# A change to a kernel

A Trainium2 kernel in raw Bass. Each change is traced through the code before it is run; then its result is given, and at the end why.

## The inputs

From the reference program:

~~~python
kernel_name = 'mk_vit_tower_d2_tok_img256_r4_cf2a62'
~~~

The reference program's inputs, by name, type and shape:

~~~text
x: float32 [4, 64, 64, 64]
L0_tok_qkv_w: float32 [192, 64]
L0_tok_qkv_b: float32 [192]
L0_tok_proj_w: float32 [64, 64]
L0_tok_proj_b: float32 [64]
L0_attn_W_qkv: float32 [192, 64]
L0_attn_W_proj: float32 [64, 64]
L0_attn_b_proj: float32 [64]
L0_attn_temperature: float32 [1]
L0_ffn_route_id: int32 [64]
L0_ffn_Wi: float32 [128, 64]
L0_ffn_bi: float32 [128]
L0_ffn_Wr: float32 [2, 16, 128, 128]
L0_ffn_br: float32 [2, 16, 128]
L0_ffn_Ws: float32 [2, 1, 128, 128]
L0_ffn_bs: float32 [2, 1, 128]
L0_ffn_Wo: float32 [64, 128]
L0_ffn_bo: float32 [64]
L1_attn_Wqkv: float32 [64, 192]
L1_attn_bqkv: float32 [192]
L1_ffn_weight: float32 [1, 8, 64, 64]
L1_ffn_proj_w: float32 [8, 64]
L1_ffn_proj_b: float32 [8]
L1_ffn_scale: float32 [1, 1, 64]
~~~

## The kernel

This version passes the check below. Parts that the changes do not touch are left out, as marked.

~~~python
from contextlib import ExitStack
import numpy as np
import concourse.bass as bass
from concourse import mybir
F32 = mybir.dt.float32
BF16 = mybir.dt.bfloat16
I32 = mybir.dt.int32
ALU = mybir.AluOpType
ACT = mybir.ActivationFunctionType
AX = mybir.AxisListType
P = 128
B, H, W, C = 4, 64, 64, 64
NH, HD = 8, 8
TOK = B * H * W
TILES = TOK // P
WIN = 8
QP = 4
NQ = QP * QP
HALF = 3
KS = QP + 2 * HALF
NKL = KS * KS
NKT = WIN * WIN
NC = W // QP
GUARD = 16
EDGES = GUARD + HALF * W
# ... lines 26 to 32 left out
NG = 8
# ... lines 34 to 44 left out
def shape_tables():
# ... lines 46 to 48 left out
    half = HD // 2
# ... lines 50 to 59 left out
    own = (np.arange(P)[:, None] == np.arange(P)[None, :] + 2 * HD) & (use < 2)[None, :]
# ... lines 61 to 80 left out
    t["edge"] = np.tile(edge.reshape(STRIPS, 2, 8, NKL)[:, :, :, order].reshape(STRIPS, 2, 8 * NKL), (B, 1, 1))
    far = np.abs(np.arange(KS)[:, None] - HALF - np.arange(QP)[None, :]) > HALF
    mask = np.zeros((2, C, NH, QP, QP), np.float32)
# ... lines 84 to 87 left out
    mask = mask.reshape(P, P)
    t["m_init"], t["q_rows"] = np.ascontiguousarray(mask.T), -mask
    i = np.arange(P, dtype=np.float64)
    t["decay"] = np.where(i[None, :] >= i[:, None], ALPHA ** -(i[:, None] + 1), 0.0).astype(np.float32)
# ... lines 92 to 102 stand in the diff
    t["decay_k"] = (ALPHA ** (P - 1 - i))[:, None].astype(np.float32)
    return t
def build(nc, a, out):
    ctx = ExitStack()
    with ctx:
        def sb(name, shape, dt=F32):
            return ctx.enter_context(nc.sbuf_tensor(name, shape, dt))
        def sem(name):
            return ctx.enter_context(nc.semaphore(name))
        bank = {n: ctx.enter_context(nc.psum_tensor("ps_" + n, [P, 512], F32)) for n in ("T", "J1", "AV", "OT")}
# ... lines 113 to 127 left out
        w_i, b_i = sb("w_i", [P, HID]), sb("b_i", [P, 1])
        experts = sb("experts", [P, NLAY, NEXP + 1, HID + 1])
        shared = sb("shared", [P, NLAY, HID + 1])
# ... lines 131 to 137 stand in the diff
        route_i, route_f, route_ok, route_x = sb("route_i", [1, 64], I32), sb("route_f", [1, 64]), sb("route_ok", [1, 64]), sb("route_x", [1, 64], I32)
        minus_half = sb("minus_half", [P, 4])
        zeros = sb("zeros", [C, 4 * C])
        xT = sb("xT", [P, 2, 512])
        t_cos, t_sin, rot = sb("t_cos", [P, 512]), sb("t_sin", [P, 512]), sb("rot", [P, 2, 512])
        prob1, rec1, aT1 = sb("prob1", [P, 4, 512]), sb("rec1", [P, 256]), sb("aT1", [P, 512])
        top1, top1_T = sb("top1", [P, 4, 32]), sb("top1_T", [P, P], BF16)
        tile_a, tile_b = sb("tile_a", [P, 2, 1024]), sb("tile_b", [P, 2, 1024])
        q_block, v_patch = tile_a, tile_b[0:NKL, :, :].rearrange("k a (p c) -> k a p c", c=C)
        key_st, key_patch, key_rows = sb("key_st", [P, KS * W + 8]), sb("key_patch", [P, 2, 8 * NKL]), sb("key_rows", [P, 2, 8 * NKL])
# ... lines 148 to 151 left out
        xn, minus_mean, shift = sb("xn", [P, 2, C]), sb("minus_mean", [P, 2]), sb("shift_pre", [P, 2])
        xnp = sb("xnp", [P, 2, 256])
        kpad, q_sb, v_sb = sb("kpad", [C, 2, QP * W]), sb("q_sb", [P, 2, 256]), sb("v_sb", [P, 2, 2, C])
        xfgT, xrT = sb("xfgT", [P, 256]), sb("xrT", [P, 256])
        ln_sb = {}
        for n, t in (("pre", 2), ("ffn", 2), ("ret", 2), ("bin", 2)):
            ln_sb[n] = (sb("stats_" + n, [P, t, 6]), sb("mv_" + n, [P, t, 2]), sb("veps_" + n, [P, t]), sb("rstd_" + n, [P, t]))
        xn_fg, xn_r = sb("xn_fg", [P, 2, P]), sb("xn_r", [P, 2, P])
        keep = sb("keep", [P, 2, NSTRIP])
        hidT = sb("hidT", [P, 3, 256])
        w_exp = sb("w_exp", [P, NLAY, HID + 1])
        ud3, kd3, v3, sd3 = sb("ud3", [P, 256]), sb("kd3", [P, 2, P]), sb("v3", [P, 2, C]), sb("sd3", [P, 2, P])
        state = sb("state", [P, 4, C])
        xs = sb("xs", [P, 256], BF16)
# ... lines 166 to 178 stand in the diff
        s_shared = sem("shared_expert_made")
        s_qk = sem("query_key_product")
        s_const = sem("constants_made")
# ... lines 182 to 184 left out
        s_placed = sem("gate_weights_placed")
        s_gate_w = sem("gate_weights_in")
        s_clear = sem("gate_rows_cleared")
        s_bias = sem("window_bias")
        def named(prefix, *names):
            return {n: sem(prefix + "_" + n) for n in names}
        def times(count, most=None):
            if isinstance(count, int):
                return max(min(count, most) if most else count, 0) + 1
            return count + 1
        s_settled = sem("settled")
        def settle(eng):
            eng.sem_inc(s_settled, 1)
        T1 = named("tok", "x_in0", "x_in1", "qk_ps", "rope_mul", "rope", "k_ps", "k_sb", "v_ps", "v_sb", "max_ps", "max_done", "top_ps", "top_sb",
                   "scores", "exp_done", "av_done", "rec_done", "attn_out", "proj", "h_done")
        T2 = named("loc", "q_in", "k_in", "edge_in0", "edge_in1", "v_in0", "v_in1", "q_block", "k_patch", "max_ps", "max_done", "maxT", "negmax",
                   "scores", "exp_done", "av_done", "rec_done", "attn_out", "proj", "h_done")
        L = named("pre", "stats", "mv", "veps", "rstd", "minus_mean", "shift", "xn", "xT_ps", "xT_sb", "kq_ps", "v_ps", "k_sb", "q_sb", "v_sb", "stored0", "stored1",
# ... lines 203 to 209 stand in the diff
            return count + 1 + CREDIT
        s_tok = [bank["S0"], bank["S1"], bank["J2"], bank["MX"]]
        k_tok = [tile_a[:, par, :].rearrange("k (w n) -> k w n", w=WIN) for par in range(2)]
        v_tok = [tile_b[:, par, :].rearrange("k (p s h e) -> k p s h e", p=4, s=2, h=4) for par in range(2)]
# ... lines 214 to 216 left out
        def rows_of(x):
            return slice(C * x, C * (x + 1))
# ... lines 219 to 221 left out
        def inside(i):
            return i if not isinstance(i, int) or 0 <= i < NSTRIP else None
# ... lines 224 to 253 left out
        def pairs(eng, part, end=1):
# ... lines 255 to 268 left out
        def value_rows(i, group):
            first, n = ((0, QP), (1, 3), (NC - 1, 3))[group]
            src = v_d[bass.ds(i * (QP * W) + GUARD + first, NC), :]
            return bass.AP(src.tensor, src.offset, [[W * C, KS], [NC * C, n], [1, NC * C]])
        def value_keys(par, group):
            at, n = ((0, QP), (QP * KS, 3), (7 * KS, 3))[group]
            return v_patch[at:at + KS * n, par, :, :].rearrange("k a c -> k (a c)")
        block = ctx.enter_context(nc.Block())
        @block.sync
        def _(sp):
# ... lines 279 to 281 left out
            later = [(q_mask[:, :], a["q_mask"]), (ones_h[:, :, :], a["ones_h"]), (q_rows[:, :], a["q_rows"]), (m_sb[:, :], a["m_init"]),
                     (decay[:, :], a["decay"]), (decay_q[:, :], a["decay_q"]), (key_rows[:, 0, :], a["key_rows"]),
                     (key_rows[:, 1, :], a["key_rows"]), (decay_k[:, :], a["decay_k"]), (w_kq2[:, :], a["w_kq2"]), (w_v2[:, :], a["w_v2"]),
# ... lines 285 to 291 stand in the diff
            def x_in(i, par):
                sp.wait_ge(T1["v_ps"], times(i - 1))
                sp.dma_start(xT[:, par, :], a["x"][bass.ds(i, 1), :, :].rearrange("a r n -> (a r) n")).then_inc(T1["x_in%d" % par], 16)
            for signal in T1.values():
                sp.sem_inc(signal, 1)
            x_in(0, 0)
            for dst, src in loads:
                sp.dma_start(dst, src).then_inc(s_w, 16)
            for n, (dst, src) in enumerate(later):
                sp.dma_start(dst, src).then_inc(s_later, 16)
                if n % 8 == 7 and n < 24:
                    x_in(n // 8 + 1, (n // 8 + 1) % 2)
            with sp.Fori(2, NT // 2) as j:
                x_in(j * 2, 0)
                x_in(j * 2 + 1, 1)
            sp.wait_ge(s_const, NCONST)
            for at in (0, FLAT - EDGES):
                sp.dma_start(k_d[:, at:at + EDGES], zeros[:, 0:EDGES]).then_inc(L["padded"], 16)
                sp.dma_start(v_d[at:at + EDGES, :].rearrange("n c -> (n c)").rearrange("(p n) -> p n", p=C), zeros[:, 0:EDGES]).then_inc(L["padded"], 16)
            def store_rows(m, par):
                at = bass.ds(m * (QP * W) + EDGES, QP * W)
                sp.wait_ge(L["k_sb"], times(m + 1))
                settle(sp)
                sp.dma_start(k_d[:, at], kpad[:, par, :]).then_inc(L["stored%d" % par], 16)
                sp.wait_ge(L["q_sb"], times(m + 1))
                settle(sp)
                sp.dma_start(q_d[bass.ds(m, 1), :, :].rearrange("t (x c) n -> c (t x) n", c=C),
                             q_sb[C:P, par, :].rearrange("c (a n) -> c a n", n=P)).then_inc(L["stored%d" % par], 16)
                sp.wait_ge(L["v_sb"], times(m + 1))
                settle(sp)
                sp.dma_start(v_d[at, :].rearrange("(p t) c -> p (t c)", t=2), v_sb[:, par, :, :].rearrange("p t c -> p (t c)")).then_inc(L["stored%d" % par], 16)
            def stored(pair, par):
                sp.wait_ge(L["stored%d" % par], times((pair + 1) * 48))
            def keys_in(i):
# ... lines 326 to 331 left out
                sp.dma_start(q_st[:, :], q_d[bass.ds(i, 1), :, :].rearrange("a r n -> (a r) n")).then_inc(T2["q_in"], 16)
            def edge_in(i, par):
                sp.wait_ge(T2["scores"], credited((i - 1) * 2))
                settle(sp)
                sp.dma_start(key_rows[EDGE[0]:C + EDGE[1] + 1, par, :], a["edge"][bass.ds(i, 1), :, :].rearrange("a x n -> (a x) n")).then_inc(T2["edge_in%d" % par], 16)
# ... lines 337 to 357 left out
            def weights_in(i):
                sp.wait_ge(FF["hid_sb"], times(i * 3))
                settle(sp)
                e = sp.value_load(route_x[0:1, bass.ds(i, 1)], min_val=0, max_val=NEXP)
                sp.dma_start(w_exp[:, :, :], experts[:, :, bass.ds(e, 1), :].rearrange("p l a n -> p l (a n)")).then_inc(FF["w_in"], 16)
            def store(i):
                sp.wait_ge(BN["y"], times(i + 1))
                settle(sp)
# ... lines 366 to 375 stand in the diff
                p, g = inside(j - 7), inside(j - 4)
                if p is not None:
                    store(p)
                if g is not None:
# ... lines 380 to 385 stand in the diff
        def _(gp):
            fills = [(tile_b[:, :, :], 0.0), (top1[:, :, :], 0.0), (ones_32[:, :, :], 0.0),
                     (ones_32[0:C, 0, 0:HD], 1.0), (ones_32[0:C, 1, HD:2 * HD], 1.0), (ones_32[C:P, 0, 2 * HD:3 * HD], 1.0),
                     (ones_32[C:P, 1, 3 * HD:4 * HD], 1.0), (experts[:, :, NEXP:NEXP + 1, :], 0.0), (xnp[:, :, :], 0.0), (xn_fg[:, :, :], 0.0),
                     (xn_r[:, :, :], 0.0), (xn_r[:, :, C:C + 1], 1.0), (kd3[:, :, :], 0.0), (minus_half[:, :], -0.5), (zeros[:, :], 0.0),
                     (kpad[:, :, :], 0.0), (state[:, :, :], 0.0), (w_parts[:, :, :, :, :], 0.0)]
# ... lines 392 to 395 left out
            for n, (dst, value) in enumerate(fills):
                if n:
                    gp.wait_ge(s_const, n)
                gp.memset(dst, value).then_inc(s_const, 1)
            gp.wait_ge(s_const, NCONST)
            def tok_turned(i, par):
# ... lines 402 to 404 left out
                gp.tensor_tensor(rot[:, par, :], t_cos[:, :], t_sin[:, :], ALU.add).then_inc(T1["rope"], 1)
# ... lines 406 to 408 left out
            gp.tensor_tensor(shared[:, :, 0:HID], shared[:, :, 0:HID],
                             ident[:, :].rearrange("p (a n) -> p a n", a=1).broadcast_to((P, NLAY, P)), ALU.add).then_inc(s_shared, 1)
            gp.wait_ge(s_shared, 1)
            for l in range(NLAY):
# ... lines 413 to 415 left out
                gp.tensor_tensor(experts[:, l, :, :], experts[:, l, :, :],
                                 shared[:, l, :].rearrange("p (a n) -> p a n", a=1).broadcast_to((P, NEXP + 1, HID + 1)), ALU.add).then_inc(s_prep, 1)
# ... lines 418 to 426 left out
            def inv_std(name, q, i):
                _, _, veps, rstd = ln_sb[name]
                gp.wait_ge(q["veps"], times(i + 1))
                gp.tensor_tensor(rstd[:, :], veps[:, :], minus_half[:, 0:veps.shape[1]], ALU.pow).then_inc(q["rstd"], 1)
            def pre_std(m):
                gp.wait_ge(L["xn"], times(m * 2))
                inv_std("pre", L, m)
                _, _, _, rstd = ln_sb["pre"]
# ... lines 435 to 441 left out
            def bias_rows(m):
                gp.wait_ge(L["xn"], times((m + 1) * 2))
                settle(gp)
                gp.tensor_tensor(h[:, bass.ds(m * 2, 2), :], h[:, bass.ds(m * 2, 2), :],
                                 bias2[:, :].rearrange("p (a c) -> p a c", a=1).broadcast_to((P, 2, C)), ALU.add).then_inc(L["biased"], 1)
            def strip_patches(i, par):
# ... lines 448 to 450 left out
                gp.tensor_tensor(q_block[:, par, :].rearrange("c (p h q) -> c p h q", h=NH, q=NQ),
                                 q_st[:, :].rearrange("c (p a q) -> c p a q", a=1, q=NQ).broadcast_to((P, 8, NH, NQ)),
                                 q_mask[:, :].rearrange("c (a h e) -> c a h e", a=1, e=1).broadcast_to((P, 8, NH, NQ)),
                                 ALU.mult).then_inc(T2["q_block"], 1)
# ... lines 455 to 466 left out
            def strip(j, par):
# ... lines 468 to 473 left out
                    strip_patches(i + 2, par)
                if not isinstance(m, int) or m < NS:
# ... lines 476 to 485 stand in the diff
                    inv_std("bin", BN, b)
                if e is not None:
                    inv_std("ffn", FF, e)
                    gp.wait_ge(FF["xn"], times((e + 1) * 2))
                    settle(gp)
                    gp.tensor_tensor(h[:, bass.ds(e * 2, 2), :], h[:, bass.ds(e * 2, 2), :],
                                     b_o[:, :].rearrange("p (a c) -> p a c", a=1).broadcast_to((P, 2, C)), ALU.add).then_inc(FF["biased"], 1)
# ... lines 493 to 496 left out
        def _(pe):
# ... lines 498 to 504 left out
            pe.matmul(bank["AV"][:, 0:C], b_v1[:, :], w_p1[:, :], start=True, stop=True).then_inc(s_bias, 1)
            pe.wait_ge(s_bias, 2)
            def tok_qk(i, pair, par):
                pe.wait_ge(T1["x_in%d" % par], times((pair + 1) * 16))
# ... lines 509 to 513 left out
            def tok_keys(i, par):
                pe.wait_ge(T1["rope"], times(i + 1))
                settle(pe)
                for half, name in enumerate(("T", "J1")):
                    at = slice(256 * half, 256 * (half + 1))
                    pe.matmul(bank[name][:, at], key_shift[:, :], rot[:, par, at], start=True, stop=True).then_inc(T1["k_ps"], 1)
            def tok_v(i, par):
# ... lines 521 to 523 left out
                for p in range(4):
                    for ab in range(2):
                        for e in range(2):
                            at = 256 + (p * 2 + ab) * 32
# ... lines 528 to 547 left out
            def tok_scores(i, par):
                pe.wait_ge(T1["top_sb"], times(i + 1))
                settle(pe)
                for p in range(4):
# ... lines 552 to 554 left out
                    for ab in range(2):
                        at = slice((p * 2 + ab) * NKT, (p * 2 + ab + 1) * NKT)
# ... lines 557 to 560 left out
            def tok_values(i, par):
# ... lines 562 to 569 left out
                for p in range(4):
                    for ab in range(2):
                        for j in range(4):
                            at = slice((p * 2 + ab) * NKT, (p * 2 + ab + 1) * NKT)
# ... lines 574 to 576 left out
            def tok_project(i):
# ... lines 578 to 581 left out
                for y in range(4):
                    for y2 in range(2):
                        for ab in range(2):
                            at = 32 * (2 * y2 + ab)
# ... lines 586 to 636 left out
            def peak(j, par, g):
# ... lines 638 to 647 left out
                for u in range(4):
                    for x in range(2):
                        at = 4 * g + u
# ... lines 651 to 658 left out
            def scores(j, par, g):
# ... lines 660 to 664 left out
                for u in range(4):
                    for x in range(2):
                        at = 4 * g + u
                        pe.matmul(s_loc[x][0:NKL, u * P:(u + 1) * P], top_half(key_rows[rows_of(x), par, at * NKL:(at + 1) * NKL]), mT[rows_of(x), par, :],
                                  start=True, stop=False)
                    for x in range(2):
                        at = 4 * g + u
# ... lines 672 to 674 left out
            def values(j, par, g):
# ... lines 676 to 684 left out
                for hd in range(4):
                    for x in range(2):
                        for e in range(2):
                            m = slice(32 * (2 * x + e), 32 * (2 * x + e + 1))
                            at = prob1[0:NKL, 2 * g + x, :].rearrange("k (p h r c) -> k h p r c", p=4, h=NH, r=QP)[:, 4 * e + hd, :, :, :]
                            pe.matmul(sums[m, 4 * g:4 * g + 4, :, :], ones_h[0:NKL, hd, :], at, start=hd == 0, stop=hd == 3)
                for u in range(4):
                    for x in range(2):
                        for e in range(2):
                            m = slice(32 * (2 * x + e), 32 * (2 * x + e + 1))
                            at = prob1[0:NKL, 2 * g + x, u * P + C * e:u * P + C * (e + 1)].rearrange("k (a r c) -> k a r c", a=4, r=QP)
                            mm = pe.matmul(attn[m, 4 * g + u, :, :, :], v_patch[:, par, 8 * x + 4 * g + u, 32 * e:32 * (e + 1)], at, start=True, stop=True)
                mm.then_inc(T2["av_done"], 1)
            def project(i, taken):
# ... lines 699 to 703 left out
                for t in range(2):
                    for a4 in range(4):
                        for r in (2 * t, 2 * t + 1):
                            for x in range(2):
                                at = C * (r % 2) + 32 * x
# ... lines 709 to 743 left out
            pe.matmul(bank["AV"][:, C:C + P], w_qT[:, :], w_kT[:, :], start=True, stop=True).then_inc(s_qk, 1)
            def strips(j, par):
                f, r, g, n, q, p = (inside(j - k) for k in (1, 2, 4, 5, 6, 7))
                turns = min(max(j, 0), NSTRIP + 3) if isinstance(j, int) else j
# ... lines 748 to 757 stand in the diff
                        pe.wait_ge(BN["clip"], times(q + 1))
                    else:
                        pe.wait_ge(BN["sign"], times(q * 7 + (k if k else 1)))
                def reduce(q, pair):
                    if pair == 0:
                        signed(q, 0)
# ... lines 764 to 772 stand in the diff
                        pe.wait_ge(BN["xg"], times(2))
                    else:
                        signed(q - 1, 7)
# ... lines 776 to 778 left out
                if f is not None or g is not None:
                    if f is not None:
                        pe.wait_ge(FF["xn"], times((f + 1) * 2))
                    if g is not None:
                        pe.wait_ge(BN["xn"], times((g + 1) * 2))
                        pe.wait_ge(BN["gates"], times(g))
                    if p is not None:
                        pe.wait_ge(BN["ys"], times(p))
# ... lines 787 to 797 left out
                if f is not None or g is not None:
# ... lines 799 to 801 left out
                    if g is not None:
                        pe.wait_ge(BN["xs"], times(g + 1))
# ... lines 804 to 806 left out
                    if g is not None:
                        pe.matmul(bank["T"][:, 0:256], w_gate[C:P, :], xfgT[C:P, :], start=True, stop=True).then_inc(BN["g_ps"], 1)
                if q is not None:
                    pe.wait_ge(BN["ysum"], times(q))
                    reduce(q, 0)
                if r is not None:
                    pe.wait_ge(RT["xn"], times((r + 1) * 2))
# ... lines 814 to 835 left out
                if p is not None:
                    pe.wait_ge(BN["ysum"], times(p + 1))
                    pe.wait_ge(BN["ys"], times(p))
                    pe.wait_ge(FF["xT_sb"], times(turns))
                    if g is not None:
# ... lines 841 to 847 stand in the diff
                    weights(5, par, unit(5, par))
                    reduce(q, 1)
                if f is not None:
# ... lines 851 to 853 left out
                if g is not None:
                    if q is not None:
                        signed(q, 4)
                    pe.wait_ge(BN["xs"], times(g + 1))
                    if isinstance(g, int) and g == 0:
                        pe.wait_ge(s_placed, 3)
# ... lines 860 to 862 left out
                    mm.then_inc(BN["x_ps"], 1)
# ... lines 864 to 883 left out
                if g is not None:
                    pe.wait_ge(BN["xg"], times(g + 1))
# ... lines 886 to 892 left out
                        pe.matmul(bank["OT"][:, 256 + t * C:256 + (t + 1) * C], sd3[:, t, :], v3[:, t, :], start=True, stop=False)
                        mm = pe.matmul(bank["OT"][:, 256 + t * C:256 + (t + 1) * C], ud3[:, t * P:(t + 1) * P], state[:, 2 * par + t, :], start=False, stop=True)
                    mm.then_inc(RT["out_ps"], 1)
# ... lines 896 to 903 stand in the diff
                    weights(0, 1 - par, ring(8, par))
            staggered(pe, strips)
        @block.scalar
        def _(act):
# ... lines 908 to 910 left out
            def tok_v(i, par):
                act.wait_ge(T1["v_ps"], times(i + 1))
                act.wait_ge(T1["av_done"], times(i - 1))
                for ab in range(2):
                    for e in range(2):
                        at = HD * (2 * e + ab)
                        act.activation(v_tok[par][rows_of(e), :, ab, :, at:at + HD],
                                       bank["OT"][rows_of(e), 256:512].rearrange("k (p s h d) -> k p s h d", p=4, s=2, d=HD)[:, :, ab, :, :], ACT.Copy).then_inc(T1["v_sb"], 1)
            def tok(j, par):
# ... lines 920 to 922 left out
                act.activation(top1_T[:, :], s_tok[3][:, 0:P], ACT.Copy, scale=-1.0).then_inc(T1["top_sb"], 1)
# ... lines 924 to 934 left out
            def pre_norm(m):
                _, mv, _, rstd = ln_sb["pre"]
# ... lines 937 to 1008 left out
            def strips(j, par):
                f, r, g, q, p = (inside(j - k) for k in (1, 2, 4, 6, 7))
                def sign(k):
                    act.wait_ge(BN["w_ps"], times(q * 8 + k + 1))
                    act.wait_ge(BN["y_part"], times(q * 4 + k // 2 - 1))
                    act.activation(sgn[:, k % 4, :], unit(k, par)[:, :], ACT.Sign).then_inc(BN["sign"], 1)
                if q is not None:
                    sign(0)
# ... lines 1017 to 1023 stand in the diff
                if g is not None:
                    act.wait_ge(BN["x_ps"], times(g))
                    act.activation(xs[:, :], bank["T"][:, 0:256], ACT.Sign).then_inc(BN["xs"], 1)
                if q is not None:
                    sign(2)
# ... lines 1029 to 1031 left out
                if r is not None:
                    act.wait_ge(RT["xT_ps"], times(r + 1))
                    act.activation(xrT[:, :], bank["OT"][:, 0:256], ACT.Copy).then_inc(RT["xT_sb"], 1)
                if q is not None:
                    sign(3)
# ... lines 1037 to 1041 left out
                if r is not None:
                    act.wait_ge(RT["ud"], times(r + 1))
                    act.activation(v3[:, :, :], bank["OT"][:, 256:384].rearrange("p (t c) -> p t c", t=2), ACT.Copy).then_inc(RT["v"], 1)
# ... lines 1045 to 1054 left out
        def _(dve):
            def moments(name, q, i, src):
                stats, mv, veps, _ = ln_sb[name]
# ... lines 1058 to 1065 left out
                dve.tensor_scalar(veps[:, :], mv[:, :, 1], EPS, None, ALU.add).then_inc(q["veps"], 1)
            def normalize(name, q, i, src, dst, turned, count):
                _, mv, _, rstd = ln_sb[name]
# ... lines 1069 to 1075 left out
                    dve.tensor_scalar(d, s, mv[:, t, 0:1], rstd[:, t:t + 1], ALU.subtract, ALU.mult).then_inc(q["xn"], 1)
# ... lines 1077 to 1083 left out
            dve.tensor_copy(bias1[:, :], bank["AV"][:, 0:C]).then_inc(s_bias, 1)
# ... lines 1085 to 1099 left out
                dve.scalar_tensor_tensor(out=t_cos[:, :], in0=bank["T"][:, :], scalar=b_qk[:, 0:1], in1=cos[:, :], op0=ALU.add, op1=ALU.mult).then_inc(T1["rope_mul"], 1)
# ... lines 1101 to 1169 left out
                dve.tensor_tensor(aT1[:, :].rearrange("m (a n) -> m a n", a=4), bank["AV"][:, :].rearrange("m (a n) -> m a n", a=4),
                                  rec2[:, :].rearrange("m (a n) -> m a n", a=1).broadcast_to((P, 4, P)), ALU.mult).then_inc(T2["attn_out"], 1)
# ... lines 1172 to 1204 left out
            def add_rows(i, ps, q):
                dve.tensor_tensor(rows(i * 2, 2), bank[ps][:, 0:128].rearrange("p (t c) -> p t c", t=2), rows(i * 2, 2), ALU.add).then_inc(q["h_done"], 1)
            def gate_weights(j):
                if j == 0:
                    dve.tensor_copy(spread[:, :], spread_f[:, :]).then_inc(s_placed, 1)
                    dve.tensor_copy(lane_sum[:, 0, :], lane_sum_f[:, :]).then_inc(s_placed, 1)
                    dve.tensor_scalar(lane_sum[:, 1, :], lane_sum_f[:, :], 1.0 / TINY, None, ALU.mult).then_inc(s_placed, 1)
                    dve.tensor_copy(half_sum[:, :], half_sum_f[:, :]).then_inc(s_qk, 1)
                    dve.wait_ge(s_qk, 2)
                    dve.tensor_copy(w_qk3[:, :], bank["AV"][:, C:C + P]).then_inc(s_qk, 1)
                    dve.wait_ge(s_gate_w, 16)
                    dve.tensor_copy(w_high, w_bin).then_inc(s_placed, 1)
                    dve.wait_ge(s_placed, 4)
                    dve.tensor_tensor(w_rest, w_bin, w_high, ALU.subtract).then_inc(s_placed, 1)
# ... lines 1219 to 1235 stand in the diff
                if q is not None:
                    dve.wait_ge(BN["w_ps"], times(q * 8 + 2))
                    dve.wait_ge(BN["y_part"], times(q * 4 - 1))
                    dve.tensor_scalar(sgn[:, 1, :], unit(1, par)[:, :], -TINY, TINY, ALU.max, ALU.min).then_inc(BN["clip"], 1)
                if r is not None:
                    normalize("ret", RT, r, row(r * 2), lambda t: xn_r[:, t, 0:C], RT["xT_ps"], r)
                    dve.wait_ge(RT["s_ps"], times(r))
                    dve.wait_ge(RT["xn"], times((r + 1) * 2))
                    dve.tensor_scalar(kd3[:, 0, 0:C + 1], xn_r[:, 0, 0:C + 1], decay_k[:, :], None, ALU.mult).then_inc(RT["kd"], 1)
                    dve.tensor_scalar(kd3[:, 1, 0:C + 1], xn_r[:, 1, 0:C + 1], decay_k[:, :], keep[:, 0, bass.ds(r, 1)], ALU.mult, ALU.mult).then_inc(RT["kd"], 1)
                if b is not None:
                    dve.wait_ge(RT["out_ps"], times(b + 1))
                    dve.tensor_tensor(rows(b * 2, 2), bank["OT"][:, 256:384].rearrange("p (t c) -> p t c", t=2), rows(b * 2, 2), ALU.add).then_inc(RT["h_done"], 1)
                if g is not None:
                    dve.wait_ge(BN["g_ps"], times(g + 1))
                    dve.wait_ge(BN["xg"], times(g))
                    dve.tensor_scalar(gates[:, :], bank["T"][:, 0:256], b_gate[:, 0:1], 0.0, ALU.add, ALU.is_gt).then_inc(BN["gates"], 1)
# ... lines 1253 to 1258 left out
                if r is not None:
                    dve.wait_ge(RT["uv_ps"], times(r + 1))
                    dve.tensor_tensor(ud3[:, :], bank["OT"][:, 0:256], decay_q[:, :], ALU.mult).then_inc(RT["ud"], 1)
                if p is not None:
                    dve.wait_ge(BN["y_ps"], times(p + 1))
                    dve.wait_ge(BN["y"], times(p))
                    dve.tensor_tensor(ys[:, :, :], bank["T"][:, 256:256 + 2 * C].rearrange("p (t c) -> p t c", t=2),
                                      scale_bc[:, :].rearrange("p (a c) -> p a c", a=1).broadcast_to((P, 2, C)), ALU.mult).then_inc(BN["ys"], 1)
                if e is not None:
                    normalize("ffn", FF, e, row(e * 2), lambda t: xn_fg[:, t, 0:C], FF["xT_ps"], turns)
                if b is not None:
                    normalize("bin", BN, b, row(b * 2), lambda t: xn_fg[:, t, C:P], FF["xT_ps"], turns)
# ... lines 1271 to 1277 stand in the diff
                    dve.wait_ge(BN["ys"], times(p + 1))
                    dve.wait_ge(BN["stored"], times(p * 16))
                    dve.tensor_tensor(yo[:, :, :], ys[:, :, :], rows(p * 2, 2), ALU.add).then_inc(BN["y"], 1)
                if r is not None:
                    dve.wait_ge(RT["s_ps"], times(r + 1))
                    dve.wait_ge(RT["state"], times(r * 2))
                    dve.scalar_tensor_tensor(out=state[:, 2 * par + 1, :], in0=state[:, 2 * par, :], scalar=float(ALPHA ** P),
                                             in1=bank["OT"][:, 384:384 + C], op0=ALU.mult, op1=ALU.add).then_inc(RT["state"], 1)
                    dve.tensor_tensor(sd3[:, :, :], bank["OT"][:, 0:256].rearrange("p (t n) -> p t n", t=2),
                                      decay[:, :].rearrange("p (a n) -> p a n", a=1).broadcast_to((P, 2, P)), ALU.mult).then_inc(RT["sd"], 1)
                    dve.wait_ge(RT["state"], times(r * 2 + 1))
                    settle(dve)
                    dve.scalar_tensor_tensor(out=state[:, (2 * par + 2) % 4, :], in0=state[:, 2 * par + 1, :], scalar=keep[:, 1, bass.ds(r, 1)],
                                             in1=bank["OT"][:, 384 + C:512], op0=ALU.mult, op1=ALU.add).then_inc(RT["state"], 1)
                if f is not None:
# ... lines 1293 to 1295 left out
                    dve.tensor_tensor(rows(f * 2, 2), bank["J1"][:, 0:128].rearrange("p (t c) -> p t c", t=2), rows(f * 2, 2), ALU.add).then_inc(FF["h_done"], 1)
# ... lines 1297 to 1303 left out
NSTRIP = TOK // 256
# ... lines 1305 to 1307 left out
def kernel(x, L0_tok_qkv_w, L0_tok_qkv_b, L0_tok_proj_w, L0_tok_proj_b, L0_attn_W_qkv, L0_attn_W_proj, L0_attn_b_proj,
# ... lines 1309 to 1313 left out
    arr = {k: v for k, v in shape_tables().items()}
    arr["x"] = np.tile(n(x).reshape(TOK // 512, WIN, W // WIN, WIN, C).transpose(0, 4, 2, 1, 3).reshape(TOK // 512, C, WIN * W), (1, 2, 1))
# ... lines 1316 to 1320 left out
    arr["w_v1"] = np.tile(w[2 * C:].T, (2, 1))
# ... lines 1322 to 1328 left out
    arr["w_kq2"], arr["w_v2"] = np.concatenate([w[C:2 * C], w[:C]]).T, w[2 * C:].T
    part = (np.arange(C) // HD % 4)[:, None, None] == np.arange(4)[None, :, None]
    arr["w_p2"] = np.tile(np.where(part, n(L0_attn_W_proj).T[:, None, :], np.float32(0.0)), (2, 1, 1))
    arr["b_p2"] = n(L0_attn_b_proj).reshape(1, C)
    arr["temp"] = n(L0_attn_temperature).reshape(1, 1)
    arr["w_i"], arr["b_i"] = n(L0_ffn_Wi).T, n(L0_ffn_bi).reshape(HID, 1)
    wr, br, ws, bs = n(L0_ffn_Wr), n(L0_ffn_br), n(L0_ffn_Ws), n(L0_ffn_bs)
    arr["experts"] = np.concatenate([wr.transpose(3, 0, 1, 2), br.transpose(2, 0, 1)[..., None]], 3)
    arr["shared"] = np.concatenate([ws[:, 0].transpose(2, 0, 1), bs[:, 0].T[..., None]], 2)
    arr["w_o"], arr["b_o"] = n(L0_ffn_Wo).T, n(L0_ffn_bo).reshape(1, C)
    arr["route"] = n(L0_ffn_route_id).reshape(1, -1)
    w, b = n(L1_attn_Wqkv), n(L1_attn_bqkv)
    arr["w_qT"], arr["w_kT"] = (np.pad(_with_bias(w[:, at:at + C], b[at:at + C]).T, ((0, 0), (0, P - C - 1))) for at in (0, C))
# ... lines 1342 to 1348 stand in the diff
    for k in ("w_p1", "b_v1", "w_kq2", "w_v2", "w_i", "w_qT", "w_kT", "w_v3"):
        arr[k] = np.pad(arr[k], ((0, P - arr[k].shape[0]), (0, 0)))
    for k, v in arr.items():
        v = np.ascontiguousarray(v)
        arrays["in_" + k] = v
        aps[k] = nc.dram_tensor("in_" + k, v.shape, mybir.dt.from_np(v.dtype), kind="ExternalInput").ap()
    o = nc.dram_tensor("out_0", (B, H * W, C), F32, kind="ExternalOutput").ap()
    build(nc, aps, o)
    return _run(nc, [arrays], core_ids=[0]).results[0]["out_0"]
~~~

## The check

Each version is built for the chip and then run in the instruction-level simulator with its race detector on. The run must end, and the outputs must be finite and agree with the reference within bounds. A version can fail by a data race, a semaphore race, a deadlock, NaN or inf, wrong values, a read of memory that it has not written, or a refusal by the build. The simulator fills memory that was never written with NaN and refuses most reads of bytes that still belong to an earlier tile.

## Change 1, to the kernel above

~~~diff
--- before.py
+++ after.py
@@ -92,11 +92,11 @@
     t["decay_q"] = np.tile((ALPHA ** (i + 1) / np.sqrt(C))[None, :], (P, 2)).astype(np.float32)
     keep = (np.arange(TOK // 256) % STRIPS != STRIPS - 1).astype(np.float32)
     t["keep"] = np.repeat(np.stack([keep, keep * np.float32(ALPHA ** P)])[None], P, 0)
-    group, lane, gate = np.arange(P) // 32, np.arange(P) % 32 // NG, np.arange(P) % NG
-    t["lane_mask"] = (lane[:, None] == np.arange(4)[None, :]).astype(np.float32)
+    half, part, lane = np.arange(P) // 64, np.arange(P) % 64 // 16, np.arange(P) % 16 // NG
+    t["part_mask"] = ((part[:, None, None] == np.arange(3)[None, :, None]) & (lane[:, None, None] == np.arange(2)[None, None, :])).astype(np.float32).reshape(P, 6)
     spread = np.zeros((P, 4, P), np.float32)
     for n in range(4):
-        spread[C + 16 * n + 4 * group + lane, n, np.arange(P)] = 1
+        spread[C + 32 * half + 2 * (4 * part + n) + lane, n, np.arange(P)] = 1
     t["spread"] = spread.reshape(P, 4 * P)
     t["half_sum"] = (np.arange(P)[:, None] % C == np.arange(C)[None, :]).astype(np.float32)
     t["lane_sum"] = (np.arange(P)[:, None] % 32 == np.arange(32)[None, :]).astype(np.float32)
@@ -131,7 +131,7 @@
         w_o, b_o = sb("w_o", [P, C]), sb("b_o", [P, C])
         w_qT, w_kT, w_qk3, w_v3 = sb("w_qT", [P, P]), sb("w_kT", [P, P]), sb("w_qk3", [P, P]), sb("w_v3", [P, C])
         w_gate, b_gate = sb("w_gate", [P, P]), sb("b_gate", [P, 1])
-        w_parts, lane_mask = sb("w_parts", [P, 16, 2, 4, 32], BF16), sb("lane_mask", [P, 4])
+        w_parts, part_mask = sb("w_parts", [P, 16, 2, 2, 32], BF16), sb("part_mask", [P, 6])
         spread_f, spread = sb("spread_f", [P, 4 * P]), sb("spread", [P, 4 * P], BF16)
         lane_sum_f, lane_sum = sb("lane_sum_f", [P, 32]), sb("lane_sum", [P, 2, 32], BF16)
         half_sum_f, half_sum, scale_bc = sb("half_sum_f", [P, C]), sb("half_sum", [P, C], BF16), sb("scale_bc", [P, C])
@@ -166,13 +166,13 @@
         gates, xg = sb("gates", [P, 256]), sb("xg", [P, 1024], BF16)
         sgn = prob1[:, :, :].bitcast(BF16)
         x_parts = [tile_a[:, :, :].rearrange("p a n -> p (a n)").bitcast(BF16), tile_b[:, :, :].rearrange("p a n -> p (a n)").bitcast(BF16)]
-        PARTS = 96
-        w_bin, w_rest = key_patch[0:PARTS, :, :].rearrange("p a n -> p (a n)")[:, 0:1024], key_rows[0:PARTS, :, :].rearrange("p a n -> p (a n)")[:, 0:1024]
-        w_high, w_mid, w_sel = rot[0:PARTS, 0, :].bitcast(BF16), rot[0:PARTS, 1, :].bitcast(BF16), q_sb[0:PARTS, :, :].rearrange("p a n -> p (a n)").bitcast(BF16)
-        ysum, ys, yo = sb("ysum", [P, 256], BF16), sb("ys", [P, 2, C]), sb("yo", [P, 2, C])
+        w_bin, w_rest = key_patch[:, :, :].rearrange("p a n -> p (a n)")[:, 0:1024], key_rows[:, :, :].rearrange("p a n -> p (a n)")[:, 0:1024]
+        w_high, w_mid, w_low = rot[:, 0, :].bitcast(BF16), rot[:, 1, :].bitcast(BF16), q_sb[:, :, :].rearrange("p a n -> p (a n)").bitcast(BF16)
+        ysum, ys, yo = sb("ysum", [P, 512], BF16), sb("ys", [P, 2, C]), sb("yo", [P, 2, C])
         k_d = nc.dram_tensor("k_d", (C, FLAT), F32, kind="Internal").ap()
         v_d = nc.dram_tensor("v_d", (FLAT, C), F32, kind="Internal").ap()
         q_d = nc.dram_tensor("q_d", (NSTRIP, P, P), F32, kind="Internal").ap()
+        x_d = nc.dram_tensor("x_d", (NSTRIP, 2, 16, 4, 1024), BF16, kind="Internal").ap()
         o_v = out.rearrange("b (t p) c -> p (b t) c", p=P)
         s_w = sem("weights_loaded")
         s_later = sem("later_weights_loaded")
@@ -203,7 +203,7 @@
                   "padded", "biased")
         FF = named("ffn", "stats", "mv", "veps", "rstd", "xn", "xT_ps", "xT_sb", "w_in", "hid_ps", "hid_sb", "biased", "out_ps", "h_done")
         RT = named("ret", "stats", "mv", "veps", "rstd", "xn", "xT_ps", "xT_sb", "uv_ps", "ud", "v", "kd", "s_ps", "sd", "state", "out_ps", "h_done")
-        BN = named("bin", "stats", "mv", "veps", "rstd", "xn", "xs", "g_ps", "gates", "x_ps", "xg", "x_in", "w_ps", "sign", "clip",
+        BN = named("bin", "stats", "mv", "veps", "rstd", "xn", "xs", "g_ps", "gates", "x_ps", "xg", "x_out", "x_in", "w_ps", "sign", "clip",
                    "y_part", "ysum", "y_ps", "ys", "y", "stored")
         CREDIT = 4
         def credited(count):
@@ -285,7 +285,7 @@
                      (w_p2[:, :, :], a["w_p2"]), (bias2[:, :], a["b_p2"].broadcast_to((P, C))), (temp[:, :], a["temp"].broadcast_to((P, 1))),
                      (w_i[:, :], a["w_i"]), (b_i[:, :], a["b_i"]), (shared[:, :, :], a["shared"]), (w_o[:, :], a["w_o"]),
                      (b_o[:, :], a["b_o"].broadcast_to((P, C))), (w_qT[:, :], a["w_qT"]), (w_kT[:, :], a["w_kT"]), (w_v3[:, :], a["w_v3"]),
-                     (w_gate[:, :], a["w_gate"]), (b_gate[:, :], a["b_gate"]), (lane_mask[:, :], a["lane_mask"]), (spread_f[:, :], a["spread"]),
+                     (w_gate[:, :], a["w_gate"]), (b_gate[:, :], a["b_gate"]), (part_mask[:, :], a["part_mask"]), (spread_f[:, :], a["spread"]),
                      (lane_sum_f[:, :], a["lane_sum"]), (half_sum_f[:, :], a["half_sum"]), (scale_bc[:, :], a["scale"].broadcast_to((P, C))), (route_i[:, :], a["route"]), (keep[:, :, :], a["keep"]),
                      (experts[:, :, 0:NEXP, :], a["experts"])]
             assert len(loads) == NFIRST and len(later) == NLATER
@@ -366,10 +366,15 @@
                 sp.dma_start(o_v[:, bass.ds(i * 2, 2), :], yo[:, :, :]).then_inc(BN["stored"], 16)
             def spread_in(g, par):
                 sp.wait_ge(BN["xg"], times(g + 1))
+                for half in range(2):
+                    sp.dma_start(x_d[bass.ds(g, 1), half, :, :, :].rearrange("a l g n -> g (a l) n"), xg[rows_of(half), :]).then_inc(BN["x_out"], 16)
                 sp.wait_ge(BN["w_ps"], times((g - 1) * 8))
-                for part in range(3):
-                    for n in range(4):
-                        sp.dma_start(x_parts[par][32 * part:32 * (part + 1), 1024 * n:1024 * (n + 1)], xg[32 * n:32 * (n + 1), :]).then_inc(BN["x_in"], 16)
+                sp.wait_ge(BN["x_out"], times((g + 1) * 32))
+                settle(sp)
+                for half in range(2):
+                    src = x_d[bass.ds(g, 1), half, :, :, :].rearrange("a l g n -> (a l) (g n)")
+                    src = bass.AP(src.tensor, src.offset, [[0, 3], [4096, 16], [1, 4096]])
+                    sp.dma_start(x_parts[par][C * half:C * half + 48, :], src).then_inc(BN["x_in"], 16)
             def strips(j, par):
                 if not isinstance(j, int) or j < NS:
                     weights_in(j)
@@ -380,6 +385,7 @@
                     spread_in(g, par)
             sp.wait_ge(T2["h_done"], times(NS))
             sp.dma_start(w_bin, a["w_bin"]).then_inc(s_gate_w, 16)
+            sp.wait_ge(s_clear, 4)
             staggered(sp, strips)
             sp.wait_ge(BN["stored"], times(16 * NS))
         @block.gpsimd
@@ -476,10 +482,11 @@
                     bias_rows(m)
             strips_ahead(gp, front, strip)
             gp.wait_ge(T2["h_done"], times(NS))
-            gp.memset(tile_a[PARTS:P, :, :], 0.0).then_inc(s_clear, 1)
-            gp.wait_ge(s_clear, 1)
-            gp.memset(tile_b[PARTS:P, :, :], 0.0).then_inc(s_clear, 1)
-            gp.wait_ge(s_clear, 2)
+            for n, (tile, at) in enumerate(((tile_a, 32), (tile_a, 96), (tile_b, 32), (tile_b, 96))):
+                if n:
+                    gp.wait_ge(s_clear, n)
+                gp.memset(tile[at:at + 32, :, :], 0.0).then_inc(s_clear, 1)
+            gp.wait_ge(s_clear, 4)
             def strips(j, par):
                 e, f, b = (inside(j - k) for k in (0, 1, 3))
                 if b is not None:
@@ -748,10 +755,12 @@
                 def weights(k, half, d):
                     settle(pe)
                     for oh in range(2):
-                        for a in range(2):
-                            at = (2 * (k % 2) + a) * 4 + k // 2
-                            mm = pe.matmul(d[:, a * 512 + oh * 256:a * 512 + (oh + 1) * 256], w_parts[:, at, oh, :, :].rearrange("r i o -> r (i o)"),
-                                           x_parts[half][:, at * 256:(at + 1) * 256], start=True, stop=True)
+                        for lanes in range(2):
+                            for x in range(2):
+                                at = 2 * k + lanes
+                                mm = pe.matmul(d[rows_of(lanes), x * 512 + oh * 256:x * 512 + (oh + 1) * 256],
+                                               w_parts[rows_of(x), at, oh, :, :].rearrange("r i o -> r (i o)"),
+                                               x_parts[half][rows_of(x), at * 256:(at + 1) * 256], start=True, stop=True)
                     mm.then_inc(BN["w_ps"], 1)
                 def signed(q, k):
                     if k == 1:
@@ -764,9 +773,10 @@
                     signed(q, 2 * pair + 1)
                     settle(pe)
                     for k in (2 * pair, 2 * pair + 1):
-                        for cg in range(4):
-                            mm = pe.matmul(bank["AV"][32 * cg:32 * (cg + 1), 0:256], lane_sum[:, int(k == 1), :], sgn[:, k % 4, cg * 256:(cg + 1) * 256],
-                                           start=k == 0, stop=k == 7)
+                        for oh in range(2):
+                            cg = 2 * (k % 2) + oh
+                            mm = pe.matmul(bank["AV"][32 * cg:32 * (cg + 1), :].rearrange("o (x t) -> o x t", x=2), lane_sum[:, int(k == 1), :],
+                                           sgn[:, k % 4, :].rearrange("r (x h t) -> r h x t", x=2, h=2)[:, oh, :, :], start=k < 2, stop=k >= 6)
                     mm.then_inc(BN["y_part"], 1)
                 if q is not None:
                     if isinstance(q, int) and q == 0:
@@ -841,7 +851,9 @@
                         pe.wait_ge(BN["gates"], times(g + 1))
                     settle(pe)
                     for t in range(2):
-                        mm = pe.matmul(bank["T"][:, 256 + t * C:256 + (t + 1) * C], ysum[:, t * P:(t + 1) * P], half_sum[:, :], start=True, stop=True)
+                        for x in range(2):
+                            mm = pe.matmul(bank["T"][:, 256 + t * C:256 + (t + 1) * C], ysum[:, 256 * x + t * P:256 * x + (t + 1) * P], half_sum[:, :],
+                                           start=x == 0, stop=x == 1)
                     mm.then_inc(BN["y_ps"], 1)
                 if q is not None:
                     signed(q, 3)
@@ -896,8 +908,8 @@
                 if n is not None:
                     if isinstance(n, int) and n == 0:
                         pe.wait_ge(s_placed, 13)
-                        pe.wait_ge(s_clear, 2)
-                    pe.wait_ge(BN["x_in"], times((n + 1) * 192))
+                        pe.wait_ge(s_clear, 4)
+                    pe.wait_ge(BN["x_in"], times((n + 1) * 32))
                 if q is not None:
                     signed(q, 6)
                 if n is not None:
@@ -1017,7 +1029,7 @@
                 if p is not None:
                     act.wait_ge(BN["y_part"], times(p * 4 + 4))
                     act.wait_ge(BN["y_ps"], times(p))
-                    act.activation(ysum[:, :], bank["AV"][:, 0:256], ACT.Copy).then_inc(BN["ysum"], 1)
+                    act.activation(ysum[:, :], bank["AV"][:, :], ACT.Copy).then_inc(BN["ysum"], 1)
                 if f is not None or g is not None:
                     act.wait_ge(FF["xT_ps"], times(j))
                     act.activation(xfgT[:, :], bank["T"][:, 0:256], ACT.Copy).then_inc(FF["xT_sb"], 1)
@@ -1219,17 +1231,18 @@
                 if j == 1:
                     dve.wait_ge(s_placed, 5)
                     dve.tensor_copy(w_mid, w_rest).then_inc(s_placed, 1)
-                    dve.tensor_copy(w_sel[0:32, :], w_high[0:32, :]).then_inc(s_placed, 1)
-                if j == 2:
-                    dve.wait_ge(s_placed, 7)
-                    dve.tensor_tensor(w_sel[64:96, :], w_rest[64:96, :], w_mid[64:96, :], ALU.subtract).then_inc(s_placed, 1)
-                    dve.tensor_copy(w_sel[32:64, :], w_mid[32:64, :]).then_inc(s_placed, 1)
-                if j == 3:
-                    dve.wait_ge(s_placed, 9)
-                if j in (3, 4):
-                    for lane in (2 * j - 6, 2 * j - 5):
-                        dve.tensor_scalar(w_parts[0:PARTS, :, :, lane, :], w_sel.rearrange("p (n h o) -> p n h o", n=16, h=2),
-                                          lane_mask[0:PARTS, lane:lane + 1], None, ALU.mult).then_inc(s_placed, 1)
+                    dve.wait_ge(s_placed, 6)
+                    dve.tensor_tensor(w_low, w_rest, w_mid, ALU.subtract).then_inc(s_placed, 1)
+                if j in (2, 3, 4):
+                    for lane in range(2):
+                        dve.wait_ge(s_placed, 7 + 2 * (j - 2) + lane)
+                        dst = w_parts[:, :, :, lane, :]
+                        src = (w_high, w_mid, w_low)[j - 2].rearrange("p (n h o) -> p n h o", n=16, h=2)
+                        own = part_mask[:, 2 * (j - 2) + lane:2 * (j - 2) + lane + 1]
+                        if j == 2:
+                            dve.tensor_scalar(dst, src, own, None, ALU.mult).then_inc(s_placed, 1)
+                        else:
+                            dve.scalar_tensor_tensor(out=dst, in0=src, scalar=own, in1=dst, op0=ALU.mult, op1=ALU.add).then_inc(s_placed, 1)
             def strips(j, par):
                 e, f, r, b, g, q, p = (inside(j - k) for k in (0, 1, 2, 3, 4, 6, 7))
                 turns = min(max(j, 0), NSTRIP + 3) if isinstance(j, int) else j
@@ -1271,7 +1284,7 @@
                 if g is not None:
                     dve.wait_ge(BN["x_ps"], times(g + 1))
                     dve.wait_ge(BN["gates"], times(g + 1))
-                    dve.wait_ge(BN["x_in"], times(g * 192))
+                    dve.wait_ge(BN["x_out"], times(g * 32))
                     dve.tensor_tensor(xg[:, :].rearrange("r (n t) -> r n t", n=4), ring(5, par)[:, :].rearrange("r (n t) -> r n t", n=4),
                                       gates[:, :].rearrange("r (a t) -> r a t", a=1).broadcast_to((P, 4, 256)), ALU.mult).then_inc(BN["xg"], 1)
                 if p is not None:
@@ -1342,7 +1355,7 @@
     arr["w_v3"] = _with_bias(w[:, 2 * C:], b[2 * C:])
     arr["w_gate"] = np.pad(np.tile(n(L1_ffn_proj_w).T, (1, P // NG)), ((C, 0), (0, 0)))
     arr["b_gate"] = np.tile(n(L1_ffn_proj_b), P // NG).reshape(P, 1)
-    arr["w_bin"] = np.tile(n(L1_ffn_weight)[0].reshape(NG, 4, 4, 4, C).transpose(3, 0, 2, 1, 4).reshape(32, -1), (3, 1))
+    arr["w_bin"] = np.repeat(n(L1_ffn_weight)[0].reshape(NG, 2, 16, 2, C).transpose(1, 3, 0, 2, 4).reshape(2, 1, 16, -1), 4, 1).reshape(P, -1)
     arr["scale"] = n(L1_ffn_scale).reshape(1, C)
     nc = _bacc.Bacc("TRN2", target_bir_lowering=False, num_devices=1)
     arrays, aps = {}, {}
~~~

### Trace

1. Hunks in order.
- Tables: `lane_mask` [P,4] becomes `part_mask` [P,6]; `spread` maps channels differently.
- Buffers: `w_parts` [P,16,2,2,32]; `w_bin`, `w_rest`, `w_high`, `w_mid` on 128 partitions; `w_low` on `q_sb`; `ysum` [P,512]; new DRAM `x_d`.
- Semaphores: `x_out` added to BN. The `later` list swaps its mask load.
- SP: `spread_in` goes through `x_d`; wait on `s_clear` 4 added before the strips.
- GpSimd: four 32-partition memsets of `tile_a`/`tile_b`, `s_clear` to 4.
- PE: `weights`, `reduce`, the y product, waits `s_clear` 4 and `x_in` 32 per strip.
- ACT: `ysum` copies all of bank AV. DVE: `gate_weights` reordered; the `xg` guard moves from `x_in` to `x_out`.
- Host: `w_bin` layout.

2. Channel mapping. `spread[C + 32 * half + 2 * (4 * part + n) + lane, n, p]` puts channel 32·half + 2·unit + lane, unit = 4·part + n, at xg row 64·half + 16·part + 8·lane + gate. The host reshape (NG,2,16,2,C), transposed (1,3,0,2,4), gives rows (half, lane, gate) and columns (unit, out). Same channel formula. The gate column is p%8 in both. This agrees.

3. `x_d` round trip. The write sends 64 xg rows as (g=4, l=16, 1024) into [l, g, n]. The read takes row l with 4096 contiguous elements, so column 1024·part + 256·n + t = 256·unit + t. The source AP `[[0, 3], [4096, 16], [1, 4096]]` is 48 rows, and the destination is `C * half : C * half + 48`. Counts match: 3·16·4096 = 48·4096. A repeated source is allowed. `value_rows` builds its AP the same way from a register offset. Are the bytes landed before the read? `sp.wait_ge(BN["x_out"], times((g + 1) * 32))` requires both stores of strip g. Closed.

4. Rows 48..63 and 112..127 of `x_parts`. The memsets cover 32..63 and 96..127 of both tiles, and SP waits for `s_clear` 4 before any strip, so rows 32..47 cannot be cleared after their load. Start partitions are 32 and 96, size 32. `part_mask` is zero for part 3, so those weights are zero too. No NaN here.

5. `gate_weights` counts. j=0 reaches `s_placed` 5. j=1: `w_mid` 6, wait 6, `w_low` 7. j=2: waits 7, 8, reaches 9. j=3: waits 9, 10, reaches 11. j=4: waits 11, 12, reaches 13. PE waits 13. The in-place read of `dst` for lane 0 at j=3 waits 9, after increment 8 wrote it. Good.

6. `weights` in PSUM. Output rows are 64·lanes + 32·lane + o; columns are x·512 + oh·256. Row tile x=0 writes only the first bank of `d`, x=1 only the second. The Trainium skill's PSUM page warns of different row tiles in one bank and quadrant; inside one unit none share. Each matmul has start and stop both true, 256 fp32 columns. Good.

7. `reduce`. cg = 2·(k%2) + oh. k=0 starts quadrants 0, 1; k=1 starts 2, 3; k=6 and 7 close them. The moving operand is [128,2,256], 512 columns, one bank. Each quadrant holds one group. `half_sum` folds row mod 64 = 32·oh + o, and the y product adds x=0 and x=1 in `ysum`. Per quadrant and column half the sums are at most 16, exact in bf16. Before strip q restarts AV, `pe.wait_ge(BN["ysum"], times(q))` requires the copy of strip q−1. Users of AV columns 256:512 in omitted strip lines cannot be seen.

8. Buffer reuse of `x_parts[par]`. Strip g waits `BN["w_ps"], times((g - 1) * 8)`, so strips up to g−2, which used the same parity, are done. No memory overlap. Overwriting `xg` for strip g waits `x_out` g·32, so the stores that read the previous contents are complete. Also closed.

9. The removed wait. Old DVE: `dve.wait_ge(BN["x_in"], times(g * 192))` before writing xg(g). It did two things: it protected xg, and it proved that all x_in DMAs of strips below g had landed before SP could see xg(g) and issue the next set. The new wait on `x_out` does only the first. Question: can x_in DMAs of two strips now be in flight on the single semaphore `x_in`?

10. First trips. Strip 0: g=0 at j=4. SP issues two x_in DMAs, 32 increments; PE's need is `times(32)` = 33, with 1 set initially. PE waits for it at n=0, j=5, near the end of the trip.
At j=5 SP runs `spread_in(1)`: it waits xg times(2), then stores to `x_d[1]`, then waits w_ps times(0), then x_out times(64), then issues two more x_in DMAs.
xg(1) needs x_ps(1) and gates(1) from PE at j=5 and x_out times(32). PE issues both before its `if n is not None` block, since the `pe.wait_ge(BN["xg"], times(g + 1))` stands earlier. None of these waits needs x_in(0).

11. Middle trip, g=8 at j=12, with x_in(7) issued at j=11. SP waits w_ps times(56): strips 0..6. Strip 6 is q at j=12; its units 1..7 are issued before `weights(0, 1 - par, ring(8, par))`, and between the `x_in` wait and that line only `signed(q, 6)` stands. So 56 is reached without PE having passed `x_in` times(8·32). SP's other waits at j=12, `FF["hid_sb"]` for strip 11, `BN["xg"]` for strip 8 and `BN["y"]` for strip 5, also come from work before the trip's end. The x_out wait is on a different pair of DMAs.

12. Does the SP queue close it? The Trainium skill's DMA page says completion is not FIFO per issuing engine, and that two DMAs in flight sharing one semaphore can let the wait pass early; it advises one semaphore per in-flight slot. PE's wait for 257 at n=7 can be met by 240 from earlier plus any mix of x_in(7) and x_in(8) increments. Two pending 16s of strip 7 can be replaced by those of strip 8. Other double-buffered loads here use parity names such as `x_in0`/`x_in1`; `x_in` in BN has one name. (The 240 just written should be 1 + 224 = 225, plus 32 from strip 7; the mixing is the same.)

13. The last trip, g = NSTRIP−1, behaves likewise. The shared counter is the root.

14. Weighing. Layout, counts, placement and PSUM use hold. The one fault is the lost ordering between x_in of strip g and x_in of strip g+1, structural on every trip from j=5. A race detector working on ordering should report a wait that different DMAs' increments can meet, before values matter. A data race on `x_parts` is the second possibility. The forecast is a semaphore race.

Verdict before the run: it fails with a semaphore race (chance of passing: 15 in 100).

### Result

The version failed with a semaphore race.

~~~text
SemaphoreRace: SP (I-589) increments semaphore 210:bin_x_in from 33 to 49 and is not ordered after PE (I-4886)'s wait for it >= 33, which can be met by SP (I-563) (incremented it to 17), SP (I-564) (incremented it to 33) and also by SP (I-564) (incremented it to 33) and this update: on hardware the wait may pass after either.
~~~

## Trying a fix

Steps 9 and 12 found it. I-563 and I-564 are strip 0's loads, to 17 and 33; I-589 is strip 1's, to 49; I-4886 is PE's wait for 33. SP must await strip g-1's loads before issuing strip g's; counts stay linear without parity semaphores.

~~~diff
--- before.py
+++ after.py
@@ -371,4 +371,5 @@
                 sp.wait_ge(BN["w_ps"], times((g - 1) * 8))
                 sp.wait_ge(BN["x_out"], times((g + 1) * 32))
+                sp.wait_ge(BN["x_in"], times(g * 32))
                 settle(sp)
                 for half in range(2):
~~~

Strip g's increments now come after all 32·g earlier ones, which is enough even when PE's wait has not run. SP waits only for its own issued loads, so no cycle forms; at g = 0 the initial count of 1 suffices. `x_out` is already awaited by SP for each strip. The remaining risk is a hidden fault, such as a left-out user of AV columns 256:512. Chance of passing: 83 in 100.

The patched version passed the check.

The pass confirms that ordering strip g's `x_in` loads behind strip g-1's cures the fault; the patched version was not run on a chip. The two strips' loads go to separate buffers, `x_parts[0]` and `x_parts[1]`. "SP must await strip g-1's loads" is too strong: it is one cure while one counter serves both parities. Separate counters, with PE's wait recounted, are another place to mend.

## Why change 1 failed

An increment that a wait does not count is safe when it is ordered after the wait, or after the increments that the wait counted. The race message shows the checker applying this. Before the change, `dve.wait_ge(BN["x_in"], times(g * 192))` ahead of each `xg` write gave the second order.

The Trainium skill's DMA page says completion is not FIFO per issuing engine and reports stale data when two in-flight DMAs share a semaphore.

The trace in hindsight. The forecast was right, and by the real cause. Step 9 decided it by separating the two jobs of the removed wait; step 10 reached the pair in the message.

Step 14 is false in "structural on every trip from j=5": NSTRIP is 64, so loads whose increments the checker does not order behind the previous strip's come at j = 5 to 67. At j = 68 the wait for n = 63 has no later load.

Step 12's "240 from earlier" was corrected there to 225, and 225 + 32 = 257 holds.

Step 10 is false in taking `gates(1)` from PE: PE issues the product behind `BN["g_ps"]`, and DVE makes `gates` from it. That chain does not need `x_in(0)` either, so the step's conclusion stands.

Step 11's placing of "units 1..7" rests partly on left-out lines; the j = 5 case does not need it. Step 7 left AV's other users open; the patched version, which keeps that code, settles it for the simulator.

To carry over. When a change moves a buffer guard to another semaphore, check whether the removed wait also kept two rounds of DMAs on one semaphore from being in flight together. If it did, and no other order puts the later round's increments after the consumer's wait or after the increments that the wait counts, the consumer's count can be met by the wrong round.
